# A change to a kernel

A Trainium2 kernel in raw Bass. Each change is traced through the code before it is run; then its result is given, and at the end why.

## The inputs

From the reference program:

~~~python
kernel_name = 'mk_gnn_resnorm_d1_gnn_r8_d41a4d'
_drawn_inputs = setup_inputs
def setup_inputs(seed: int=0):
    np.random.seed(seed)
    _w = jnp.asarray
    def _rec_inputs():
        import jax
        import jax.numpy as jnp
        _gk = jax.random.key(seed)
        x = -0.0001978 + 0.9998 * jax.random.normal(jax.random.fold_in(_gk, 1), (12500, 64), jnp.float32)
        _s = jax.random.randint(jax.random.fold_in(_gk, 2), (100000,), 0, 12500, jnp.int32)
        _d = jax.random.randint(jax.random.fold_in(_gk, 3), (100000,), 0, 12500, jnp.int32)
        _loop = jnp.arange(12500, dtype=jnp.int32)
        src = jnp.concatenate([_s, _d, _loop])
        dst = jnp.concatenate([_d, _s, _loop])
        _o = jnp.argsort(dst, stable=True)
        src = src[_o]
        dst = dst[_o]
        edge_attr_64 = 5.93493e-05 + 1.00006 * jax.random.normal(jax.random.fold_in(_gk, 11), (212500, 64), jnp.float32)
        return (x, src, dst, edge_attr_64)
    x, src, dst, edge_attr_64 = _rec_inputs()
    def _L0_gnn_setup():
        import jax, jax.numpy as jnp
        import numpy as np
        N = 12500
        E = 150000
        D = 64
        def leaky_relu(x, slope=0.2):
            return jnp.where(x >= 0, x, slope * x)
        key = jax.random.key(seed)
        ks = jax.random.split(key, 10)
        indices = jax.random.randint(ks[0], (2, E), 0, N, dtype=jnp.int64)
        features = jax.random.normal(ks[1], (N, D), dtype=jnp.float32)
        e_r = jax.random.normal(ks[2], (E, D), dtype=jnp.float32)
        s = 1.0 / np.sqrt(D)
        W1_w = jax.random.normal(ks[3], (D, D), dtype=jnp.float32) * s
        W1_b = jax.random.normal(ks[4], (D,), dtype=jnp.float32) * s
        W2_w = jax.random.normal(ks[5], (D, D), dtype=jnp.float32) * s
        W2_b = jax.random.normal(ks[6], (D,), dtype=jnp.float32) * s
        Watt_w = jax.random.normal(ks[7], (D, D), dtype=jnp.float32) * s
        Watt_b = jax.random.normal(ks[8], (D,), dtype=jnp.float32) * s
        return {'indices': indices, 'features': features, 'e_r': e_r, 'num_nodes': N, 'W1_w': W1_w, 'W1_b': W1_b, 'W2_w': W2_w, 'W2_b': W2_b, 'Watt_w': Watt_w, 'Watt_b': Watt_b}
    _L0_gnn_all = _L0_gnn_setup()
    _L0_gnn_in = {k: v for k, v in _L0_gnn_all.items() if k in ('W1_w', 'W1_b', 'W2_w', 'W2_b', 'Watt_w', 'Watt_b')}
    del _L0_gnn_all
    return {'x': x, 'src': src, 'dst': dst, 'edge_attr_64': edge_attr_64, 'L0_gnn_W1_w': _L0_gnn_in['W1_w'], 'L0_gnn_W1_b': _L0_gnn_in['W1_b'], 'L0_gnn_W2_w': _L0_gnn_in['W2_w'], 'L0_gnn_W2_b': _L0_gnn_in['W2_b'], 'L0_gnn_Watt_w': _L0_gnn_in['Watt_w'], 'L0_gnn_Watt_b': _L0_gnn_in['Watt_b']}
def setup_inputs(seed=0):
    import zlib
    import numpy as np
    out = dict(_drawn_inputs(seed))
    spreads = {}
    factors = {'L0_gnn_Watt_b': 4.767}
    for name, (base, spread) in spreads.items():
        noise = np.random.default_rng([zlib.crc32(name.encode()), seed]).standard_normal(out[name].shape)
        drawn = base * np.exp(spread * noise) if base else spread * noise
        out[name] = jnp.asarray(drawn.astype(out[name].dtype))
    for name, factor in factors.items():
        out[name] = (out[name] * factor).astype(out[name].dtype)
    return out
~~~

## The kernel

This version passes the check below. Parts that the changes do not touch are left out, as marked.

~~~python
from collections import namedtuple
from contextlib import ExitStack
import concourse.bass as bass
from concourse import mybir
ALU = mybir.AluOpType
ACT = mybir.ActivationFunctionType
AX = mybir.AxisListType
F32 = mybir.dt.float32
BF16 = mybir.dt.bfloat16
I32 = mybir.dt.int32
P = 128
MAIN = 17
TAIL = 2
TILES = MAIN + TAIL
CHUNK = 4
BUFS = 4
SEARCH_ROW = 1700
STEP = 8
PIECES = 4
MASKED = float(2 ** 100)
FAR = MASKED
LOWEST = -3.0e38
SLOPE = 0.2
EPS_ALPHA = 1e-9
EPS_NORM = 1e-5
Block = namedtuple("Block", "n four two fours twos known")
def at_block(turn, k):
    return Block(turn * BUFS + k, k % BUFS, k % 2, turn + k // BUFS, turn * 2 + k // 2, isinstance(turn, int))
def gnn_layer(nc, x, src, dst, edge_attr, w1, b1, w2, b2, watt, batt, out):
    N, D = x.shape
    E, = src.shape
    BLOCKS = (N + P - 1) // P
    LAST = BLOCKS - 1
    LAST_NODES = N - LAST * P
    WINDOW = TILES * P
    ROWS = E // SEARCH_ROW
    CHUNKS = [range(a, min(a + CHUNK, TILES)) for a in range(0, TILES, CHUNK)]
    NC = len(CHUNKS)
    PIECE_CHUNKS = [range(a, min(a + 2, NC)) for a in range(0, NC, 2)]
    NP = len(PIECE_CHUNKS)
    ROW = (2 + TAIL) * P
    SUMS = 3 * (D + 1)
    STEPS = [range(a, min(a + STEP, BLOCKS)) for a in range(0, BLOCKS, STEP)]
    ROW_STEP, FIRST_STEP, WINDOW_STEP = 0, 11, 12
    LAG = 13
    PIECE = STEP * (len(STEPS) // PIECES)
    TURNS = (BLOCKS - 2) // BUFS
    EARLY = LAST - 4
    DEVIATED = [(0, EARLY), (EARLY, LAST), (LAST, BLOCKS)]
    POOLED = [(0, EARLY // 2), (EARLY // 2, EARLY)]
    NORMED = [(EARLY, LAST), (LAST, BLOCKS)]
    SCALE = D ** -0.5
    LANES = ROWS
    STATE = D + 2
# ... lines 55 to 58 left out
    with ExitStack() as ctx:
        def sb(name, shape, dt=F32):
            return ctx.enter_context(nc.sbuf_tensor(name, shape, dt))
        def bank(name, dt=F32):
            return ctx.enter_context(nc.psum_tensor(name, [P, 512 * 4 // mybir.dt.size(dt)], dt))
        def sem(name):
            return ctx.enter_context(nc.semaphore(name))
        def by_chunk(name):
            return [sem(f"{name}_{c}") for c in range(NC)]
        def by_piece(name):
            return [sem(f"{name}_{p}") for p in range(NP)]
        table = nc.dram_tensor("table", (N, 2 * D), F32, kind="Internal").ap()
        state = nc.dram_tensor("state", (BLOCKS * P + P, STATE), F32, kind="Internal").ap()
# ... lines 72 to 108 left out
        start_row = sb("start_row", [1, P])
        count_row = sb("count_row", [1, P])
        start_i = sb("start_i", [1, P], I32)
        count_i = sb("count_i", [1, P], I32)
        src_i = [sb(f"src_i{k}", [P, TILES], I32) for k in range(BUFS)]
        dst_i = [sb(f"dst_i{k}", [P, TILES], I32) for k in range(BUFS)]
        edge = [sb(f"edge{k}", [P, TILES, D]) for k in range(2)]
        got = [sb(f"got{k}", [P, TILES, 2 * D + 1]) for k in range(BUFS)]
        row_i = [sb(f"row_i{k}", [1, ROW], I32) for k in range(2)]
        hot = [sb(f"hot{k}", [P, TILES, P], BF16) for k in range(BUFS)]
        hotT = [sb(f"hotT{k}", [P, TILES, P], BF16) for k in range(2)]
        raw = [sb(f"raw{k}", [P, TILES]) for k in range(2)]
        base = sb("base", [P, 1])
# ... lines 122 to 161 left out
        def part(width, dt=F32):
            taken[0] += width
            return spare[0:LANES, 2 * (taken[0] - width):2 * taken[0]].bitcast(dt)
# ... lines 165 to 183 left out
        consts = sem("consts")
# ... lines 185 to 187 left out
        x_set = sem("x_set")
# ... lines 189 to 209 left out
        h_sb = sem("h_sb")
        part_done = [sem(f"part_done{k}") for k in range(3)]
        rest_done = [sem(f"rest_done{k}") for k in range(2)]
        table_out = sem("table_out")
        h3_ready = sem("h3_ready")
        index_in = [sem(f"index_in{k}") for k in range(BUFS)]
        edge_in = [sem(f"edge_in{k}") for k in range(2)]
        gathered = [[sem(f"gathered{k}_{c}") for c in range(NC)] for k in range(BUFS)]
        row_in = [sem(f"row_in{k}") for k in range(2)]
        hot_built = by_chunk("hot_built")
        hot_ps = by_piece("hot_ps")
        hot_sb = by_piece("hot_sb")
        hd_ready = by_piece("hd_ready")
        added = by_chunk("added")
        tanh_done = by_chunk("tanh_done")
        scored = by_chunk("scored")
# ... lines 226 to 233 left out
        weighted = by_piece("weighted")
# ... lines 235 to 265 left out
        def pipeline(e, step):
            def turn(t, k):
                step(*(at_block(t, k + j) for j in (-3, -2, -1, 0, 1, 2)))
            for k in range(-1, BUFS):
                turn(0, k)
            with e.Fori(1, TURNS) as t:
                for k in range(BUFS):
                    turn(t, k)
            for k in range(TURNS * BUFS, BLOCKS + 3):
                turn(0, k)
        def exists(b):
            return not b.known or 0 <= b.n < BLOCKS
        def follows(b, n):
            return not b.known or b.n >= n
        def cols(c):
            return CHUNKS[c][0], CHUNKS[c][-1] + 1
        def piece(p):
            return CHUNKS[PIECE_CHUNKS[p][0]][0], CHUNKS[PIECE_CHUNKS[p][-1]][-1] + 1
        def expanded(g):
            k = g % (2 * CHUNK)
            return ps_hd[g // (2 * CHUNK)][:, k * D:(k + 1) * D]
        def node_rows(t, b, a, z):
            if b.known:
                return t[:, b.n, a:z]
            return t[:, bass.ds(b.n, 1), a:z].rearrange("p a d -> p (a d)")
        def h_rest(s, part):
            n = len(STEPS[s])
            return hrest[part][s % 2][:, 0:n * D].rearrange("p (b d) -> p b d", d=D)
        def normalise(e, a, z, centred, normed, count):
            y = hx[:, a:z, 0:D]
            e.tensor_tensor(y, y, stats[:, a:z, 0:1].to_broadcast([P, z - a, D]), ALU.subtract).then_inc(centred, 1)
            e.wait_ge(centred, count)
            e.tensor_tensor(y, y, rstd[:, a:z].rearrange("p (b a) -> p b a", a=1).to_broadcast([P, z - a, D]),
                            ALU.mult).then_inc(normed, 1)
        def is_general(e):
            e.wait_ge(windows_ready, 1)
            return e.value_load(general_i[0:1, 0:1], min_val=0, max_val=2 * E) > 0
        def piece_blocks(e, body):
            for k in range(PIECES):
                a, z = k * PIECE, (k + 1) * PIECE if k < PIECES - 1 else BLOCKS
                with e.Fori(0, z - a) as i:
                    body(Block(i + a, 0, 0, 0, 0, False), k, i)
        @block.sync
        def _(sp):
            def load_x(k):
                a, z = k * PIECE, (k + 1) * PIECE if k < PIECES - 1 else LAST
                sp.dma_start(x_piece[k][:, 0:z - a, :], x[a * P:z * P, :].rearrange("(b p) d -> p b d", p=P))\
                    .then_inc(x_in[k], 16)
            load_x(0)
            sp.wait_ge(consts, 2)
            for k in range(2):
                sp.dma_start(watt2[k * D:(k + 1) * D, k * D:(k + 1) * D], watt).then_inc(watt_in, 16)
# ... lines 318 to 320 left out
            sp.dma_start(next_first[0:ROWS - 1, :], dst.rearrange("(r c) -> r c", r=ROWS)[1:ROWS, 0:1],
                         allow_slow_non_contiguous=True).then_inc(next_in, 16)
            for k in range(1, PIECES):
                load_x(k)
            sp.dma_start(x_piece[PIECES - 1][0:LAST_NODES, LAST - (PIECES - 1) * PIECE, :], x[LAST * P:N, :]).then_inc(x_in[PIECES - 1], 16)
            sp.dma_start(w12[:, 0, :], w1).then_inc(w12_in, 16)
            sp.dma_start(w12[:, 1, :], w2).then_inc(w12_in, 16)
# ... lines 328 to 330 left out
            for s, blocks in enumerate(STEPS):
                sp.wait_ge(x_set, min(s // (PIECE // STEP), PIECES - 1) + 1)
                sp.wait_ge(h_sb, s + 1)
                a, z = blocks[0], min(blocks[-1] + 1, LAST)
                sp.dma_start(table[a * P:z * P, :].rearrange("(b p) d -> p b d", p=P), hx[:, a:z, :])\
                    .then_inc(table_out, 16)
            sp.dma_start(table[LAST * P:N, :], hx[0:LAST_NODES, LAST, :]).then_inc(table_out, 16)
            def first_edge(b):
                return sp.value_load(start_i[0:1, b.n:b.n + 1] if b.known else start_i[0:1, bass.ds(b.n, 1)],
                                     min_val=0, max_val=E - WINDOW)
            def load_indices(b, o):
                for tile, vector in ((src_i[b.four], src), (dst_i[b.four], dst)):
                    sp.dma_start(tile[:, 0:MAIN], vector[bass.ds(o, MAIN * P)].rearrange("(p g) -> p g", g=MAIN))\
                        .then_inc(index_in[b.four], 16)
                    sp.dma_start(tile[:, MAIN:TILES],
                                 vector[bass.ds(o + MAIN * P, TAIL * P)].rearrange("(g p) -> p g", p=P),
                                 allow_slow_non_contiguous=True).then_inc(index_in[b.four], 16)
            def load_edges(b, o):
                sp.dma_start(edge[b.two][:, 0:MAIN, :],
                             edge_attr[bass.ds(o, MAIN * P), :].rearrange("(p g) d -> p g d", g=MAIN))\
                    .then_inc(edge_in[b.two], 16)
                sp.dma_start(edge[b.two][:, MAIN:TILES, :],
                             edge_attr[bass.ds(o + MAIN * P, TAIL * P), :].rearrange("(g p) d -> p g d", p=P))\
                    .then_inc(edge_in[b.two], 16)
            def load_row(b, o):
                ends = dst[bass.ds(o, MAIN * P)].rearrange("(a p g) -> a p g", a=1, g=MAIN)[:, :, 0:MAIN:MAIN - 1]
                sp.dma_start(row_i[b.two][:, 0:2 * P].rearrange("a (p e) -> a p e", e=2), ends,
                             allow_slow_non_contiguous=True).then_inc(row_in[b.two], 16)
                sp.dma_start(row_i[b.two][:, 2 * P:ROW],
                             dst[bass.ds(o + MAIN * P, TAIL * P)].rearrange("(a n) -> a n", a=1))\
                    .then_inc(row_in[b.two], 16)
            def step(third, before, prev, b, nxt, ahead):
                if not exists(b):
                    return
                edges_at = first_edge(b)
                indices_at = first_edge(ahead) if exists(ahead) else None
                if follows(b, 2):
                    sp.wait_ge(scored[NC - 1], b.n - 1)
                    sp.wait_ge(ids_set, b.n - 1)
                load_edges(b, edges_at)
                load_row(b, edges_at)
                if exists(ahead):
                    load_indices(ahead, indices_at)
            def general_tile(t):
                sp.wait_ge(g_put, (t + 1) * 16)
                sp.dma_start(g_edge, edge_attr.rearrange("(p c) d -> p c d", p=LANES)[:, bass.ds(t, 1), :]
                             .rearrange("p c d -> p (c d)")).then_inc(g_in[0], 16)
                for k, tile, vector in ((1, g_src, src), (2, g_dst, dst)):
                    sp.dma_start(tile, vector.rearrange("(p c) -> p c", p=LANES)[:, bass.ds(t, 1)],
                                 allow_slow_non_contiguous=True).then_inc(g_in[k], 16)
            with sp.If(is_general(sp)):
                with sp.Fori(0, E // LANES) as t:
                    general_tile(t)
                sp.wait_ge(g_put, (E // LANES + 1) * 16)
                for k in range(PIECES):
                    a, z = k * PIECE, (k + 1) * PIECE if k < PIECES - 1 else BLOCKS
                    sp.dma_start(state_piece[k][:, 0:z - a, :],
                                 state[a * P:z * P, :].rearrange("(b p) d -> p b d", p=P)).then_inc(g_back, 16)
            with sp.Else():
                for n in range(2):
                    load_indices(at_block(0, n), first_edge(at_block(0, n)))
                pipeline(sp, step)
            def store(a, z):
                sp.dma_start(out[a * P:z * P, :].rearrange("(b p) d -> p b d", p=P), hx[:, a:z, 0:D])\
                    .then_inc(stored, 16)
            for k, (a, z) in enumerate(POOLED):
                sp.wait_ge(pool_normed, k + 1)
                store(a, z)
# ... lines 399 to 404 left out
        def _(pool):
            pool.memset(watt2[:, :], 0.0).then_inc(consts, 1)
            pool.memset(x_piece[PIECES - 1][:, LAST - (PIECES - 1) * PIECE, :], 0.0).then_inc(consts, 1)
            pool.iota(bound_row_i[:, :], pattern=[[P, P]], base=0, channel_multiplier=0).then_inc(consts, 1)
            pool.iota(bound_i[:, :], pattern=[[0, 1]], base=0, channel_multiplier=P).then_inc(consts, 1)
            pool.memset(ident[:, :], 0.0).then_inc(consts, 1)
            pool.wait_ge(consts, 5)
            pool.affine_select(out=ident[:, :], in_=ident[:, :], compare_op=ALU.not_equal, fill=1.0,
                               base=0, pattern=[[-1, P]], channel_multiplier=1).then_inc(consts, 1)
            pool.iota(iota_i[:, :], pattern=[[1, P]], base=0, channel_multiplier=0).then_inc(consts, 1)
            for k in range(BUFS):
                pool.memset(got[k][:, MAIN:TILES, 0:2 * D], 0.0).then_inc(consts, 1)
            def place_x(k):
                pool.wait_ge(x_in[k], 16 if k < PIECES - 1 else 32)
                a, z = k * PIECE, (k + 1) * PIECE if k < PIECES - 1 else BLOCKS
                pool.tensor_copy(hx[:, a:z, D:2 * D], x_piece[k][:, 0:z - a, :]).then_inc(x_set, 1)
            place_x(0)
            pool.wait_ge(row_ready, 1)
            pool.indirect_dma_start(rows_i[0:BLOCKS + 1, :], None, dst.rearrange("(r c) -> r c", r=ROWS),
                                    bass.IndirectOffsetOnAxis(ap=row_idx[0:BLOCKS + 1, :], axis=0),
                                    bounds_check=ROWS - 1, oob_is_err=True).then_inc(rows_got, 16)
            for k in range(1, PIECES):
                place_x(k)
            pool.wait_ge(x_set, PIECES)
            pool.wait_ge(consts, 11)
            pool.wait_ge(table_out, 16 * (len(STEPS) + 1))
            pool.wait_ge(xT_ps, len(STEPS))
            def gather(third, before, prev, b, nxt, ahead):
                if not exists(b):
                    return
                if follows(b, BUFS):
                    pool.wait_ge(weighted[0], b.n - (BUFS - 1))
                pool.wait_ge(index_in[b.four], (b.fours + 1) * 64)
                n = pool.value_load(count_i[0:1, b.n:b.n + 1] if b.known else count_i[0:1, bass.ds(b.n, 1)],
                                    min_val=0, max_val=E)
                for c, tiles in enumerate(CHUNKS):
                    if c in (2, 4) and follows(b, BUFS):
                        pool.wait_ge(consts, 11)
                        pool.wait_ge(weighted[c // 2], b.n - (BUFS - 1))
                    for g in tiles:
                        def rows():
                            pool.indirect_dma_start(got[b.four][:, g, 0:2 * D], None, table,
                                                    bass.IndirectOffsetOnAxis(ap=src_i[b.four][:, g:g + 1], axis=0),
                                                    bounds_check=N - 1, oob_is_err=True)\
                                .then_inc(gathered[b.four][c], 16)
                        if g < MAIN:
                            rows()
                        else:
                            with pool.If(n > g * P):
                                rows()
                            with pool.Else():
                                pool.inc_swdge_sem([gathered[b.four][c]], [16], mode="add")
            def general_tile(t):
                def rows(k, tile, source, index):
                    pool.indirect_dma_start(tile, None, source, bass.IndirectOffsetOnAxis(ap=index, axis=0),
                                            bounds_check=source.shape[0] - 1, oob_is_err=True).then_inc(g_got[k], 16)
                loads, tiles = pool.to_reg((t + 1) * 16), pool.to_reg(t + 1)
                pool.wait_ge(consts, 11)
                pool.wait_ge(g_in[1], loads)
                pool.wait_ge(g_in[2], loads)
                rows(0, g_source, table, g_src)
                rows(1, g_target, table, g_dst)
                rows(2, g_old, state, g_dst)
                pool.wait_ge(consts, 11)
                pool.wait_ge(g_new_done, tiles)
                pool.indirect_dma_start(state, bass.IndirectOffsetOnAxis(ap=g_to, axis=0), g_new, None,
                                        bounds_check=state.shape[0] - 1, oob_is_err=True).then_inc(g_put, 16)
            with pool.If(is_general(pool)):
                pool.memset(g_lower, 1.0).then_inc(g_lower_set, 1)
# ... lines 474 to 478 left out
                pool.dma_start(state.rearrange("(p c) d -> p c d", p=P),
                               state_piece[0][:, 0:1, :].to_broadcast([P, BLOCKS + 1, STATE])).then_inc(g_put, 16)
                pool.wait_ge(g_put, 16)
                with pool.Fori(0, E // LANES) as t:
# ... lines 483 to 489 left out
        def _(act):
            act.wait_ge(w_ps, 1)
            act.activation(watt2T[:, :], ps_misc[:, 0:P], ACT.Copy).then_inc(w_sb, 1)
            def copy_xT(s):
                n = len(STEPS[s]) * D
                act.wait_ge(xT_ps, s + 1)
                if s >= 2:
                    act.wait_ge(h_ps, s - 1)
                act.activation(xT[s % 2][:, 0:n], ps_hd[s % 2][:, 0:n], ACT.Copy).then_inc(xT_sb, 1)
            def split_h(s, part):
                a, z = STEPS[s][0], STEPS[s][-1] + 1
                if part == 0:
                    act.wait_ge(h_sb, s + 1)
                    h, scale = hx[:, a:z, 0:D], SCALE
                else:
                    act.wait_ge(rest_done[part - 1], s + 1)
                    h, scale = h_rest(s, part - 1), 1.0
                act.activation(h3[:, a:z, part, :], h, ACT.Copy, scale=scale).then_inc(part_done[part], 1)
# ... lines 508 to 518 left out
            def copy_hot(b, p):
                a, z = piece(p)
                act.wait_ge(hot_ps[p], b.n + 1)
                if follows(b, 2):
                    act.wait_ge(hd_ready[p], b.n - 1)
                ps = ps_hot[(b.two + p) % 2][:, 0:(z - a) * P].rearrange("p (g e) -> p g e", e=P)
                act.activation(hotT[b.two][:, a:z, :], ps, ACT.Copy).then_inc(hot_sb[p], 1)
            def tanh(b, c):
                a, z = cols(c)
                act.wait_ge(added[c], b.n + 1)
                act.activation(edge[b.two][:, a:z, :], edge[b.two][:, a:z, :], ACT.Tanh).then_inc(tanh_done[c], 1)
            def set_ids(b):
                act.wait_ge(index_in[b.four], (b.fours + 1) * 64)
                if follows(b, 1):
                    act.wait_ge(arg_done, b.n)
                ids = dst_i[b.four][:, 0:MAIN]
                act.activation(here[:, :], ids, ACT.Copy, scale=FAR)
                act.activation(away[:, :], ids, ACT.Copy, scale=-FAR).then_inc(here_set, 1)
                act.wait_ge(here_set, b.n + 1)
                act.activation(from_first[:, :], ids, ACT.Identity, bias=here[:, 0:1], scale=-FAR)
                act.activation(from_last[:, :], ids, ACT.Identity, bias=away[:, MAIN - 1:MAIN], scale=FAR)
                act.wait_ge(row_in[b.two], (b.twos + 1) * 32)
                act.activation(row_here[:, :], row_i[b.two][:, :], ACT.Copy, scale=FAR).then_inc(ids_set, 1)
            def weigh(b):
                act.wait_ge(arg_done, b.n + 1)
                act.activation(weight[:, :], arg[:, :], ACT.Exp).then_inc(weights_done, 1)
            def split(b, k, p):
                a, z = piece(p)
                if k == 0:
                    act.wait_ge(weighted[p], b.n + 1)
                    if p == 0 and follows(b, 1):
                        act.wait_ge(summed, b.n)
# ... lines 551 to 553 left out
            def copy_sum_prod(b):
                act.wait_ge(spT_ps, b.n + 1)
                act.activation(sum_prodT[:, :], m_spT, ACT.Copy).then_inc(spT_sb, 1)
            def deviations(k):
                a, z = DEVIATED[k]
                act.wait_ge(y_done, z)
                act.activation(std[:, a:z], stats[:, a:z, 1], ACT.Sqrt, bias=eps_col[:, 0:1]).then_inc(std_ready, 1)
            def step(third, before, prev, b, nxt, ahead):
                if exists(b):
                    tanh(b, 0)
                    tanh(b, 1)
                if exists(nxt):
                    copy_hot(nxt, 0)
                if exists(prev):
                    weigh(prev)
                if exists(b):
                    tanh(b, 2)
                if exists(nxt):
                    copy_hot(nxt, 1)
                    copy_hot(nxt, 2)
                if exists(prev):
                    for p in range(NP):
                        split(prev, 0, p)
                if exists(b):
                    tanh(b, 3)
                if exists(prev):
                    for p in range(NP):
                        split(prev, 1, p)
                if exists(b):
                    tanh(b, 4)
                    set_ids(b)
                if exists(before):
                    copy_sum_prod(before)
                if b.known and b.n == LAST:
                    deviations(0)
            def general_tile(t):
                act.wait_ge(g_added, t + 1)
                act.activation(g_edge, g_edge, ACT.Tanh).then_inc(g_tanh_done, 1)
                act.wait_ge(g_args, t + 1)
                act.activation(g_prob, g_arg, ACT.Exp)
                act.activation(g_keep, g_fade, ACT.Exp).then_inc(g_exps, 1)
# ... lines 595 to 605 left out
        def _(pe):
            pe.wait_ge(consts, 6)
            pe.wait_ge(watt_in, 32)
            pe.transpose(ps_misc[:, 0:P], watt2[:, :], ident[:, :]).then_inc(w_ps, 1)
            def transpose_x(s):
                if s % (PIECE // STEP) == 0 and s // (PIECE // STEP) < PIECES:
                    k = s // (PIECE // STEP)
                    pe.wait_ge(x_in[k], 16 if k < PIECES - 1 else 32)
                if s >= 2:
                    pe.wait_ge(xT_sb, s - 1)
# ... lines 616 to 622 left out
            def project(s):
                pe.wait_ge(xT_sb, s + 1)
                if s >= 2:
                    pe.wait_ge(h_sb, s - 1)
                for k in range(0, len(STEPS[s]), 2):
                    last = pe.matmul(ps_sc[s % 2][:, k * D:(k + 2) * D], xT[s % 2][:, k * D:(k + 2) * D],
                                     watt2T[:, :], start=True, stop=True)
                last.then_inc(h_ps, 1)
# ... lines 631 to 702 left out
            def transpose_sum_prod(b):
                pe.wait_ge(sp_done, b.n + 1)
                pe.transpose(m_spT, sum_prod[:, :], ident[:, :]).then_inc(spT_ps, 1)
            def dense(b):
                pe.wait_ge(spT_sb, b.n + 1)
                pe.matmul(a_out, sum_prodT[:, :], w12T[:, :], start=True, stop=True).then_inc(out_ps, 1)
# ... lines 709 to 711 left out
            def step(third, before, prev, b, nxt, ahead):
                if exists(third):
                    dense(third)
                if exists(b):
                    expand(b, 0)
                if exists(prev):
                    lay_rows(prev)
                if exists(b):
                    expand(b, 1)
                    expand(b, 2)
                if exists(prev):
                    lay_back(prev)
                if exists(before):
                    for p in range(NP):
                        sum_edges(before, p)
                if exists(nxt):
                    for p in range(NP):
                        transpose_hot(nxt, p)
                if exists(before):
                    transpose_sum_prod(before)
            def general_tile(t):
                pe.wait_ge(g_wide, t + 1)
                pe.transpose(ps_hd[0][0:LANES, 0:LANES], g_dst_wide, ident[0:LANES, 0:LANES])
                pe.transpose(ps_hd[1][0:LANES, 0:LANES], g_score_wide, ident[0:LANES, 0:LANES])\
                    .then_inc(g_wide_ps, 1)
                pe.wait_ge(g_sent_done, t + 1)
                pe.matmul(ps_sc[0][0:LANES, 0:D + 1], g_same, g_sent, start=True, stop=True).then_inc(g_sums_ps, 1)
            def general_block(b, k, i):
                pe.matmul(a_sum[:, 0:D + 1], ident[:, :], state_piece[k][:, bass.ds(i, 1), 0:D + 1].rearrange("p a d -> p (a d)"),
                          start=True, stop=True).then_inc(summed, 1)
                transpose_sum_prod(b)
                dense(b)
                pe.wait_ge(own["z1"], b.n + 1)
# ... lines 745 to 752 left out
        def _(dve):
            done = [0]
            def link(ins):
                done[0] += 1
                ins.then_inc(dve_c, 1)
                dve.wait_ge(dve_c, done[0])
# ... lines 759 to 781 left out
            BOUNDS = BLOCKS + 1
            def pick_rows():
                dve.wait_ge(row_ps, 1)
                link(dve.tensor_scalar(row_f[0:BOUNDS, :], ps_acc[0:BOUNDS, 0:1], float(ROWS - 1), None, ALU.min))
                dve.tensor_copy(row_idx[0:BOUNDS, :], row_f[0:BOUNDS, :]).then_inc(row_ready, 1)
            def find_first():
                dve.wait_ge(rows_got, 16)
                link(dve.tensor_scalar(below[0:BOUNDS, :], rows_i[0:BOUNDS, :], bound[0:BOUNDS, 0:1], None,
                                       ALU.is_lt))
                link(dve.tensor_reduce(below_n[0:BOUNDS, :], below[0:BOUNDS, :], AX.X, ALU.add))
                dve.scalar_tensor_tensor(out=first[0:BOUNDS, :], in0=row_f[0:BOUNDS, :], scalar=float(SEARCH_ROW),
                                         in1=below_n[0:BOUNDS, :], op0=ALU.mult, op1=ALU.add)\
                    .then_inc(first_ready, 1)
# ... lines 795 to 805 left out
            def step_h(s):
                a, z = STEPS[s][0], STEPS[s][-1] + 1
                dve.wait_ge(h_ps, s + 1)
                dve.tensor_tensor(hx[:, a:z, 0:D], ps_sc[s % 2][:, 0:(z - a) * D].rearrange("p (b d) -> p b d", d=D),
                                  batt_bc[:, :].rearrange("p (a d) -> p a d", a=1).to_broadcast([P, z - a, D]),
                                  ALU.add).then_inc(h_sb, 1)
# ... lines 812 to 841 left out
            dve.wait_ge(h3_ready, 1)
            dve.wait_ge(x_set, PIECES)
            dve.wait_ge(xT_ps, len(STEPS))
            for k in range(BUFS):
                dve.memset(got[k][:, :, 2 * D:2 * D + 1], 1.0).then_inc(ones_set, 1)
            dve.memset(gap[:, :], 0.0).then_inc(gap_set, 1)
            dve.memset(row_gap[:, :], 0.0).then_inc(gap_set, 1)
            dve.wait_ge(ones_set, BUFS)
            dve.wait_ge(gap_set, 2)
            def chain(name, ins, b):
                ins.then_inc(own[name], 1)
                dve.wait_ge(own[name], b.n + 1)
            def place(b):
                dve.wait_ge(index_in[b.four], (b.fours + 1) * 64)
                if follows(b, 1):
                    dve.wait_ge(hot_built[NC - 1], b.n)
                chain("rel", dve.tensor_scalar(
                    dst_rel[:, :, :], dst_i[b.four][:, :].rearrange("p (g a) -> p g a", a=1).to_broadcast([P, TILES, 2]),
                    base[:, 0:1], None, ALU.subtract), b)
                chain("base", dve.tensor_scalar(base[:, :], base[:, :], float(P), None, ALU.add), b)
            def build_hot(b, c):
                a, z = cols(c)
                if c == 0 and follows(b, BUFS):
                    dve.wait_ge(summed, b.n - (BUFS - 1))
                dve.tensor_tensor(
                    hot[b.four][:, a:z, :].rearrange("p g (n a) -> p g n a", a=2),
                    iota_h[:, :].rearrange("p (z n a) -> p z n a", z=1, a=2).to_broadcast([P, z - a, P // 2, 2]),
                    dst_rel[:, a:z, :].rearrange("p g (z a) -> p g z a", z=1).to_broadcast([P, z - a, P // 2, 2]),
                    ALU.is_equal).then_inc(hot_built[c], 1)
            def add(b, c):
                a, z = cols(c)
                if c == 0:
                    dve.wait_ge(edge_in[b.two], (b.twos + 1) * 32)
                dve.wait_ge(gathered[b.four][c], (b.fours + 1) * (16 * (z - a)))
                dve.tensor_tensor(edge[b.two][:, a:z, :], edge[b.two][:, a:z, :], got[b.four][:, a:z, 0:D],
                                  ALU.add).then_inc(added[c], 1)
            def dot(b, c):
                a, z = cols(c)
                dve.wait_ge(consts, 11)
                dve.wait_ge(tanh_done[c], b.n + 1)
                dve.wait_ge(hd_ready[c // 2], b.n + 1)
                for k, g in enumerate(CHUNKS[c]):
                    last = dve.tensor_tensor_reduce(
                        out=edge[b.two][:, g, :], in0=edge[b.two][:, g, :],
                        in1=expanded(g), scale=1.0, scalar=0.0,
                        op0=ALU.mult, op1=ALU.add, accum_out=raw[b.two][:, g:g + 1])
                last.then_inc(scored[c], 1)
            def finish_scores(b):
                dve.wait_ge(scored[NC - 1], b.n + 1)
                chain("score", dve.scalar_tensor_tensor(out=score[:, :], in0=raw[b.two][:, :], scalar=SLOPE,
                                                        in1=raw[b.two][:, :], op0=ALU.mult, op1=ALU.max), b)
                chain("fwd", dve.tensor_tensor_scan(run_max[:, :], gap[:, 0:MAIN], score[:, 0:MAIN], LOWEST,
                                                    ALU.add, ALU.max), b)
                ends = MAIN - 1
                dve.tensor_tensor_scan(part_max[:, ends::-1], gap[:, MAIN:0:-1], run_max[:, ends::-1], LOWEST,
                                       ALU.add, ALU.max).then_inc(runs_done, 1)
            def scan_row(b):
                dve.wait_ge(rows_ps, b.n + 1)
                chain("row", dve.tensor_tensor_scan(row_max[:, :], row_gap[:, 0:ROW], ps_row[0:1, 0:ROW], LOWEST,
                                                    ALU.add, ALU.max), b)
                dve.tensor_tensor_scan(row_max[:, ROW - 1::-1], row_gap[:, ROW:0:-1], row_max[:, ROW - 1::-1], LOWEST,
                                       ALU.add, ALU.max).then_inc(row_done, 1)
            def exponents(b):
                dve.wait_ge(back_ps, b.n + 1)
                chain("first", dve.scalar_tensor_tensor(out=first_max[:, :], in0=from_first[:, :], scalar=m_back[:, 0:1],
                                                        in1=part_max[:, :], op0=ALU.add, op1=ALU.max), b)
                chain("last", dve.scalar_tensor_tensor(out=edge_max[:, :], in0=from_last[:, :], scalar=m_back[:, 1:2],
                                                       in1=first_max[:, :], op0=ALU.add, op1=ALU.max), b)
                dve.tensor_tensor(arg[:, MAIN:TILES], score[:, MAIN:TILES], m_back[:, 2:2 + TAIL], ALU.subtract)
                dve.tensor_tensor(arg[:, 0:MAIN], score[:, 0:MAIN], edge_max[:, :], ALU.subtract).then_inc(arg_done, 1)
            def set_gaps(b):
                dve.wait_ge(ids_set, b.n + 1)
                dve.wait_ge(arg_done, b.n)
                dve.tensor_tensor(gap[:, 1:MAIN], here[:, 0:MAIN - 1], here[:, 1:MAIN], ALU.subtract)
                chain("gap", dve.tensor_tensor(row_gap[:, 1:ROW], row_here[:, 0:ROW - 1], row_here[:, 1:ROW],
                                               ALU.subtract), b)
            def weight_rows(b, p):
                a, z = piece(p)
                if p == 0:
                    dve.wait_ge(weights_done, b.n + 1)
                dve.tensor_tensor(rows[:, a:z, :], got[b.four][:, a:z, D:2 * D + 1],
                                  weight[:, a:z].rearrange("p (g d) -> p g d", d=1).to_broadcast([P, z - a, D + 1]),
                                  ALU.mult).then_inc(weighted[p], 1)
            def rest(b, k, p):
                a, z = piece(p)
                dve.wait_ge(part_set[k][p], b.n + 1)
                if k == 0:
                    dve.tensor_tensor(rows[:, a:z, :], rows[:, a:z, :], parts[:, a:z, 0, :], ALU.subtract)\
                        .then_inc(rest_set[p], 1)
                else:
                    dve.tensor_tensor(parts[:, a:z, 2, :], rows[:, a:z, :], parts[:, a:z, 1, :], ALU.subtract)\
                        .then_inc(parts_done[p], 1)
            def neighbours(b, split_sums=True):
                dve.wait_ge(summed, b.n + 1)
                if split_sums:
                    chain("sum", dve.tensor_reduce(sums[:, :], a_sum.rearrange("p (s d) -> p d s", s=3), AX.X, ALU.add), b)
                else:
                    chain("sum", dve.tensor_copy(sums[:, :], a_sum[:, 0:D + 1]), b)
                chain("den", dve.tensor_scalar(den[:, :], sums[:, D:D + 1], EPS_ALPHA, None, ALU.add), b)
                chain("rden", dve.reciprocal(rden[:, :], den[:, :]), b)
                dve.tensor_scalar(h_neigh[:, :], sums[:, 0:D], rden[:, 0:1], None, ALU.mult)\
                    .then_inc(h_neigh_done, 1)
                dve.wait_ge(h_neigh_done, b.n + 1)
                xb = node_rows(hx, b, D, 2 * D)
                dve.tensor_tensor(sum_prod[:, 0:D], h_neigh[:, :], xb, ALU.add)
                dve.tensor_tensor(sum_prod[:, D:2 * D], h_neigh[:, :], xb, ALU.mult).then_inc(sp_done, 1)
            def residual(b, part):
                if part == 0:
                    dve.wait_ge(out_ps, b.n + 1)
                    dve.tensor_tensor(z1[:, :], a_out, b12[:, :], ALU.add).then_inc(own["z1"], 1)
                    return
                dve.wait_ge(own["z1"], b.n + 1)
                chain("z2", dve.scalar_tensor_tensor(out=z2[:, :], in0=z1[:, :], scalar=SLOPE, in1=z1[:, :],
                                                     op0=ALU.mult, op1=ALU.max), b)
                chain("y", dve.tensor_tensor(y_new[:, :], node_rows(hx, b, D, 2 * D), z2[:, :], ALU.add), b)
                dve.bn_stats(bn6[:, :], y_new[:, :]).then_inc(own["bn"], 1)
                dve.tensor_copy(node_rows(hx, b, 0, D), y_new[:, :])
                dve.wait_ge(consts, 11)
                dve.wait_ge(own["bn"], b.n + 1)
                chain("aggr", dve.bn_aggr(mean_var[:, :], bn6[:, :]), b)
                dve.tensor_copy(node_rows(stats, b, 0, 2), mean_var[:, :]).then_inc(y_done, 1)
            def invert(k):
                a, z = DEVIATED[k]
                dve.wait_ge(std_ready, k + 1)
                dve.reciprocal(rstd[:, a:z], std[:, a:z]).then_inc(rstd_ready, 1)
            def normalise_part(k):
                invert(k + 1)
                dve.wait_ge(rstd_ready, k + 2)
                normalise(dve, *NORMED[k], centred, normed, k + 1)
            def step(third, before, prev, b, nxt, ahead):
                if exists(third):
                    residual(third, 0)
                if exists(prev):
                    finish_scores(prev)
                if exists(third):
                    residual(third, 1)
                if exists(b):
                    add(b, 0)
                if exists(nxt):
                    place(nxt)
                    build_hot(nxt, 0)
                    build_hot(nxt, 1)
                if exists(prev):
                    scan_row(prev)
                if exists(b):
                    add(b, 1)
                    dot(b, 0)
                if exists(nxt):
                    build_hot(nxt, 2)
                    build_hot(nxt, 3)
                    build_hot(nxt, 4)
                if exists(prev):
                    exponents(prev)
                if exists(b):
                    add(b, 2)
                    dot(b, 1)
                if exists(prev):
                    for p in range(NP):
                        weight_rows(prev, p)
                if exists(b):
                    add(b, 3)
                if exists(prev):
                    for p in range(NP):
                        rest(prev, 0, p)
                if exists(b):
                    dot(b, 2)
                    add(b, 4)
                if exists(before):
                    neighbours(before)
                if exists(b):
                    dot(b, 3)
                if exists(prev):
                    for p in range(NP):
                        rest(prev, 1, p)
                if exists(b):
                    dot(b, 4)
                    set_gaps(b)
            LINKS = 19
            def general_tile(t):
                links = [0]
                def own_next(ins):
                    links[0] += 1
                    ins.then_inc(g_own, 1)
                    dve.wait_ge(g_own, t * LINKS + links[0])
                dve.wait_ge(g_in[2], (t + 1) * 16)
                own_next(dve.tensor_copy(g_dst_f, g_dst))
                own_next(dve.tensor_copy(g_dst_wide, g_dst_f.to_broadcast([LANES, LANES])))
                dve.wait_ge(g_in[0], (t + 1) * 16)
                for k in range(3):
                    dve.wait_ge(g_got[k], (t + 1) * 16)
                dve.tensor_tensor(g_edge, g_edge, g_source[:, 0:D], ALU.add).then_inc(g_added, 1)
                dve.wait_ge(g_tanh_done, t + 1)
                own_next(dve.tensor_tensor(g_edge, g_edge, g_target[:, 0:D], ALU.mult))
                own_next(dve.tensor_reduce(g_raw, g_edge, AX.X, ALU.add))
                own_next(dve.tensor_scalar(g_scaled, g_raw, SCALE, None, ALU.mult))
                own_next(dve.scalar_tensor_tensor(out=g_score, in0=g_scaled, scalar=SLOPE, in1=g_scaled,
                                                  op0=ALU.mult, op1=ALU.max))
                dve.tensor_copy(g_score_wide, g_score.to_broadcast([LANES, LANES])).then_inc(g_wide, 1)
                dve.wait_ge(g_wide_ps, t + 1)
                own_next(dve.tensor_scalar(g_same, ps_hd[0][0:LANES, 0:LANES], g_dst_f, None, ALU.is_equal))
                own_next(dve.tensor_scalar(g_far, ps_hd[0][0:LANES, 0:LANES], g_dst_f, -MASKED,
                                           ALU.not_equal, ALU.mult))
                own_next(dve.tensor_tensor(g_far, g_far, ps_hd[1][0:LANES, 0:LANES], ALU.add))
                own_next(dve.tensor_reduce(g_most, g_far, AX.X, ALU.max))
                own_next(dve.tensor_tensor(g_new[:, D + 1:D + 2], g_most, g_old[:, D + 1:D + 2], ALU.max))
                own_next(dve.tensor_tensor(g_arg, g_score, g_new[:, D + 1:D + 2], ALU.subtract))
                dve.tensor_tensor(g_fade, g_old[:, D + 1:D + 2], g_new[:, D + 1:D + 2], ALU.subtract)\
                    .then_inc(g_args, 1)
                own_next(dve.tensor_tensor(g_before, g_same, g_lower, ALU.mult))
                own_next(dve.tensor_reduce(g_earlier, g_before, AX.X, ALU.max))
                own_next(dve.tensor_tensor(g_rise, g_slot, g_dst_f, ALU.subtract))
                own_next(dve.tensor_tensor(g_move, g_rise, g_earlier, ALU.mult))
                own_next(dve.tensor_tensor(g_scaled, g_dst_f, g_move, ALU.add))
                own_next(dve.tensor_copy(g_to, g_scaled))
                dve.wait_ge(g_exps, t + 1)
                dve.tensor_copy(g_sent[:, D:D + 1], g_prob)
                dve.tensor_scalar(g_sent[:, 0:D], g_source[:, D:2 * D], g_prob, None, ALU.mult)\
                    .then_inc(g_sent_done, 1)
                own_next(dve.tensor_scalar(g_new[:, 0:D + 1], g_old[:, 0:D + 1], g_keep, None, ALU.mult))
                dve.wait_ge(g_sums_ps, t + 1)
                dve.tensor_tensor(g_new[:, 0:D + 1], g_new[:, 0:D + 1], ps_sc[0][0:LANES, 0:D + 1], ALU.add)\
                    .then_inc(g_new_done, 1)
                assert links[0] == LINKS, links
            def general_block(b, k, i):
                neighbours(b, False)
                residual(b, 0)
                residual(b, 1)
# ... lines 1069 to 1084 left out
_INS = ['x', 'src', 'dst', 'edge_attr_64', 'L0_gnn_W1_w', 'L0_gnn_W1_b', 'L0_gnn_W2_w', 'L0_gnn_W2_b',
        'L0_gnn_Watt_w', 'L0_gnn_Watt_b']
def kernel(**inputs):
# ... lines 1088 to 1092 left out
    for name in _INS:
        a = _np.ascontiguousarray(inputs[name])
        arrays[f"in_{name}"] = a
        args.append(nc.dram_tensor(f"in_{name}", a.shape, mybir.dt.from_np(a.dtype), kind="ExternalInput").ap())
    args.append(nc.dram_tensor("out_0", arrays["in_x"].shape, F32, kind="ExternalOutput").ap())
# ... lines 1098 to 1101 left out
~~~

## The check

Each version is built for the chip and then run in the instruction-level simulator with its race detector on. The run must end, and the outputs must be finite and agree with the reference within bounds. A version can fail by a data race, a semaphore race, a deadlock, NaN or inf, wrong values, a read of memory that it has not written, or a refusal by the build. The simulator fills memory that was never written with NaN and refuses most reads of bytes that still belong to an earlier tile. The race detector takes semaphore waits and drains, with what follows from them, as order. Queue order serves between TensorE's matmuls and transposes, except in the row-tile case below; on another engine it does not order a compute instruction's write after an earlier compute instruction's read, whatever the distance. It also counts as data races, when nothing orders them, two engines on one PSUM bank and 32-partition quadrant, reads included; two matmuls from different row tiles of one tiling mode into one bank and quadrant; and two Pool instructions in which different Q7 cores both read or both write the same 16 partitions, the cores being counted from each operand's start partition. A wait on an engine's compute instruction covers its earlier compute instructions. Most reads of SBUF or PSUM bytes last written under another tensor's name are refused, padding included.

## Change 1, to the kernel above

~~~diff
--- before.py
+++ after.py
@@ -445,7 +445,7 @@
                         def rows():
                             pool.indirect_dma_start(got[b.four][:, g, 0:2 * D], None, table,
                                                     bass.IndirectOffsetOnAxis(ap=src_i[b.four][:, g:g + 1], axis=0),
-                                                    bounds_check=N - 1, oob_is_err=True)\
+ compute_op=ALU.add)\
                                 .then_inc(gathered[b.four][c], 16)
                         if g < MAIN:
                             rows()
~~~

### Trace

1. The diff has one hunk, inside `rows()` of Pool's `gather`. The arguments `bounds_check=N - 1, oob_is_err=True` go and `compute_op=ALU.add` comes in. It touches the indirect DMA from `table` by `src_i[b.four][:, g:g + 1]` into `got[b.four][:, g, 0:2 * D]`, with the increment of `gathered[b.four][c]`. Shapes and the semaphore stay as they were.

2. Syntax and legality. The line before ends `axis=0),`, so the new line continues the argument list and closes the call. Does an accumulating DMA suit this queue? The Trainium skill's DMA page says that accumulate during a DMA is tied to SWDGE (GpSimd), and Pool issues this one. Source and destination are both F32, so there is no cast. Nothing printed shows a refusal.

3. Does dropping `bounds_check=N - 1` expose a bad address? `src` is drawn by `randint(..., 0, 12500)` and by `arange(12500)`, so every index is in 0..12499, and `table` has N = 12500 rows. No index leaves the table.

4. What the DMA does now. Each of 128 rows was a plain overwrite of 128 floats in `got`. It is now destination = destination + table row, so the old contents of `got` are read. Who writes them before the first gather?

5. Block 0 uses slot 0. The printed writes to `got[0]` are `pool.memset(got[k][:, MAIN:TILES, 0:2 * D], 0.0)`, which covers tiles 17 and 18, and the DVE memset of column `2 * D:2 * D + 1`, which is the ones column. Tiles 0 to 16, columns 0 to 127, get no zero from either. In the unchanged kernel the gather itself was, as far as the printed lines show, their first writer. For c = 0, g = 0 the sum is therefore prior contents plus `table[src]`.

6. Could another buffer occupy those bytes? The declaration of `x_piece` is left out. The waits on `x_set` and `xT_ps` before the gather and before the ones memset suggest that it may lie over `got`, though this is not shown. Its size is 24 blocks * 64 * 4 = 6144 bytes, or 26 * 256 = 6656 for the last piece, against 17 * 129 * 4 = 8772 bytes for the main tiles. Even such an overlay would leave the region of tiles 13 to 16 without a printed writer. Without an overlay, all 17 tiles are unwritten. Unwritten memory is NaN in the simulator, and NaN plus a finite row stays NaN.

7. Follow block 0. `add` waits for `gathered[0][c]` at 16 * 4 = 64 (16 * 3 = 48 for c = 4) and adds `got[0][:, a:z, 0:D]` into `edge[0]`. The activation takes Tanh of it, `dot` reduces it into `raw[0]`, and the scans and Exp carry it to `weight`. `weight_rows` also multiplies columns D:2D+1 of `got` into `rows`. The bad values reach the block sums and `out`.

8. Middle trip: block 4 reuses slot 0. The waits `weighted[0] >= 1`, `weighted[1] >= 1` and `weighted[2] >= 1` (chunks 0, 2, 4) protect the reader, but nothing clears the slot. Even with a zeroed start, block 4 would hold block 0's row plus its own. The last block, n = 97, slot 1, would carry the sum of 25 gathers (blocks 1, 5, ..., 97). So finite wrong values stand behind the NaN.

9. Is there a new race from the destination read? The tail memsets are covered by `pool.wait_ge(consts, 11)`. The previous gather into the slot is covered through `gathered`, `add` or `weight_rows`, and then `weighted`. The ones column is disjoint from 0:128. Each tile g has its own destination, so no two in-flight accumulates share bytes. No unordered pair appears.

10. Counts: each DMA still adds 16, and the skipped tail tile still adds 16 by `inc_swdge_sem`, so `(b.fours + 1) * (16 * (z - a))` is met. No deadlock follows.

11. Weighing. The general branch is not at issue for these random graphs, as far as the printed lines show. The certain fault is an accumulate onto a `got` that nobody cleared. In block 0 it picks up NaN from unwritten main tiles. A refusal of the read (if the bytes carry another tensor's name in the left-out lines) is the next possibility, and stale finite sums come after that. The forecast is that NaN turns up on the way.

Verdict before the run: it produces NaN or inf (chance of passing: 2 in 100).

### Result

The version read memory that it had not written, or went out of bounds.

~~~text
RuntimeError: Attempt to read data for sbuf tensor got0 (id: 57) accessed memory that's partially uninitialized
~~~

## Trying a fix

Step 5 found this fault: the refused tensor got0 is slot 0, read by the accumulating gather before any write to its main tiles; id 57 is only its number. Step 8 adds reuse, so every piece needs zeroing per block, not once.

~~~diff
--- before.py
+++ after.py
@@ -233,4 +233,5 @@
         weights_done = sem("weights_done")
         weighted = by_piece("weighted")
+        got_clear = by_piece("got_clear")
         part_set = [by_piece(f"part_set{k}") for k in range(2)]
         rest_set = by_piece("rest_set")
@@ -442,4 +443,8 @@
                         pool.wait_ge(consts, 11)
                         pool.wait_ge(weighted[c // 2], b.n - (BUFS - 1))
+                    if c % 2 == 0:
+                        a, z = piece(c // 2)
+                        pool.memset(got[b.four][:, a:z, 0:2 * D], 0.0).then_inc(got_clear[c // 2], 1)
+                        pool.wait_ge(got_clear[c // 2], b.n + 1)
                     for g in tiles:
                         def rows():
~~~

Each piece is zeroed after its last readers, ordered by weighted, and Pool waits for the memset before issuing the gathers, so zero plus a table row is the row. The ones column stays outside 0:2 * D, and skipped tail tiles hold finite zeros. Each block adds one to each of three new semaphores, matching b.n + 1. The remaining risks are the semaphore total and the accumulating gather's handling after this first refusal. Chance of passing: 87 in 100.

The patched version passed the check.

The run confirms that zeroing each piece before its gathers ends the refusal; nothing was run on a chip. The message shows only that part of what was read was unwritten, so the try's "before any write to its main tiles" goes further than the message and the printed lines show. The patch cures the fault at first use and at slot reuse. It adds a memset and a wait for each piece: Pool waits for `got_clear` before it issues a piece's gathers. The accumulate now adds each row to zeros, so `got` receives the plain gather's values. No other printed DMA accumulates.

## Why change 1 failed

The rule that decides is the check's refusal of unwritten bytes. An accumulate is also a read: the Trainium skill's DMA page says that it reads its destination and writes it later. Before the change the plain gather wrote the main tiles' columns 0 to 127 without reading them, so it needed no earlier writer, and at each slot reuse it overwrote the old row.

A run on a chip would give wrong values: old bytes would be added in, and slot reuse would add earlier blocks' rows.

The trace in hindsight. The forecast missed the outcome but found the cause. Step 5 decided it.

Step 7, "The bad values reach the block sums and `out`", and step 11, "NaN turns up on the way", are false as forecasts: the simulator refused the read itself, so no NaN travelled on from it. Step 11 ranked the refusal second and tied it to another tensor's name; the message speaks of uninitialized bytes.

The result settles that part of the slot was unwritten when it was read. Whether `x_piece` overlays `got` rests on left-out lines and stays open, and with it whether the plain gather was the first writer of all these bytes, as step 5 has it. Step 8's stale sums were not run; in the patched version each piece is zeroed again for every block.

To carry over. When a plain DMA becomes an accumulating one, list who writes every destination byte before the first transfer and again before each slot reuse. An unwritten destination may be refused at the read, before any NaN spreads.
